# A change to a kernel

A Trainium2 kernel in raw Bass. Each change is traced through the code before it is run; then its result is given, and at the end why.

## The inputs

From the reference program:

~~~python
kernel_name = 'mk_decoder_postln_d1_seqx_r8_1c3205'
~~~

The reference program's inputs, by name, type and shape:

~~~text
x: float32 [4, 256, 256]
ctx_512: float32 [4, 256, 64]
L0_attn_W_qkv: float32 [256, 768]
L0_attn_W_out: float32 [256, 256]
L0_attn_b_out: float32 [256]
L0_xattn_Wq: float32 [64, 64]
L0_xattn_Wk: float32 [64, 64]
L0_xattn_gamma_raw: float32 []
L0_ffn_gate_w: float32 [8, 256]
L0_ffn_w_gate: float32 [8, 128, 256]
L0_ffn_w_up: float32 [8, 128, 256]
L0_ffn_w_down: float32 [8, 256, 128]
L0_ffn_sh_gate: float32 [256, 256]
L0_ffn_sh_up: float32 [256, 256]
L0_ffn_sh_down: float32 [256, 256]
L0_ffn_se_gate_w: float32 [1, 256]
~~~

## The kernel

This version passes the check below. Parts that the changes do not touch are left out, as marked.

~~~python
from contextlib import ExitStack
import concourse.bass as bass
from concourse import mybir
F32 = mybir.dt.float32
BF16 = mybir.dt.bfloat16
I32 = mybir.dt.int32
U32 = mybir.dt.uint32
ALU = mybir.AluOpType
ACT = mybir.ActivationFunctionType
AX = mybir.AxisListType
P = 128
FP8_MAX = 448.0
LN_EPS = 1e-5
TOP_K_RATIO = 0.3
E4M3_LEAST_NORMAL = 2.0 ** -6
E4M3_ROUNDER = 1.5 * 2.0 ** 20
EXPONENT_BITS = 0x7F800000
LOWEST = -3.0e38
WARM = 9
def decoder_layer(nc, x, ctx_512, W_qkv, W_out, b_out, Wq, Wk, gamma_raw, gate_w, w_gate, w_up, w_down,
                  sh_gate, sh_up, sh_down, se_gate_w, out):
    B, S, C = x.shape
    TOK = B * S
    NT = TOK // P
    QT = S // P
    KC = C // P
    NH = 16
    HD = C // NH
    HG = P // HD
    D = ctx_512.shape[2]
    SIM_HEADS = 4
    SIM_SCALE = 1.0 / ((D // SIM_HEADS) ** 0.5 * SIM_HEADS)
    TOPK = max(1, int(S * TOP_K_RATIO))
    ROUNDS = (TOPK + 7) // 8
    NE, HM, _ = w_gate.shape
    HS = sh_gate.shape[0]
    NS = HS // P
    NF = NE + NS
    NW = NE + 1
    SLOT = 32
    NG = NH // 4
    ER = 8
    NSF = KC * QT * HG // 2
    assert HM == P and QT == 2 and KC == 2 and D == 64
    es = ExitStack()
    with es:
        def sb(name, shape, dt=F32):
            return es.enter_context(nc.sbuf_tensor(name, shape, dt))
        def sem(name):
            return es.enter_context(nc.semaphore(name))
# ... lines 51 to 62 left out
        gw_nat = sb("gw_nat", [NW, C])
# ... lines 64 to 67 left out
        headmask = sb("headmask", [P, HG])
# ... lines 69 to 76 left out
        sim = sb("sim", [P, NT, S])
# ... lines 78 to 95 left out
        k8 = sb("k8", [P, KC, S], BF16)
        q8 = sb("q8", [P, 2, KC, S], BF16)
        kmask = sb("kmask", [P, 2, NH, S], BF16)
# ... lines 99 to 137 left out
        comb_dram = nc.dram_tensor("comb_dram", (B, NW, S), F32, kind="Internal").ap()
        bank = {n: es.enter_context(nc.psum_tensor(n, [P, 512], F32))
# ... lines 140 to 142 left out
        place, count = {}, {n: 0 for n in bank}
        def plan(key, name):
            place[key] = (name, count[name])
            count[name] += 1
        four = ("AV0", "AV1", "MG", "MU")
        NWT = 3 * KC * NF // 4
        NWG = 2 * KC * NF // 4
# ... lines 150 to 156 left out
        plan(("cq", 0, 1), "SA0")
        plan(("cq", 1, 1), "ST0")
        plan(("sim", 2), "ST0")
        plan(("sim", 3), "ST0")
        early = [("xt", 0), ("xt", 1), ("qk", 0), ("qk", 1), ("xt", 2), ("xt", 3)]
        early += [("qk", n) for n in range(2, 8)] + [("v", n) for n in range(4)] + [("wt", n) for n in range(NWG)]
        for n, key in enumerate(early):
            plan(key, four[n % 4])
        for n in range(4):
            plan(("mx", n), "ST1")
        for b in range(B):
            for h in range(NH):
                plan(("st", b, h), ("ST0", "ST1")[h % 2])
            plan(("av", b, 0), "AV0")
# ... lines 171 to 196 left out
        def begin_fill(pe, key):
            name, n = place[key]
            assert emitted[name] == n, (key, name)
            emitted[name] += 1
            if n:
                pe.wait_ge(emptied[name], n)
            return bank[name]
        def end_fill(ins, key):
            ins.then_inc(filled[place[key][0]], 1)
        def full(eng, key):
            name, n = place[key]
            eng.wait_ge(filled[name], n + 1)
            return bank[name]
        def release(ins, key):
            ins.then_inc(emptied[place[key][0]], 1)
        def read_out(eng, key):
            name, n = place[key]
            eng.wait_ge(emptied[name], n + 1)
# ... lines 215 to 217 left out
        ld_wg, ld_wu, ld_wd, ld_gw, ld_wout = sem("ld_wg"), sem("ld_wu"), sem("ld_wd"), sem("ld_gw"), sem("ld_wout")
# ... lines 219 to 227 left out
        km_done = [sem(f"kmask{g}_done") for g in range(KC)]
# ... lines 229 to 241 left out
        NP2 = NF // 2
# ... lines 243 to 246 left out
        def _(sp):
# ... lines 248 to 260 left out
            sp.dma_start(wg_nat[:, 0:NE, :], w_gate.rearrange("e h c -> h e c")).then_inc(ld_wg, 16)
            sp.dma_start(wg_nat[:, NE:NF, :], sh_gate.rearrange("(s h) c -> h s c", h=P)).then_inc(ld_wg, 16)
            sp.dma_start(wu_nat[:, 0:NE, :], w_up.rearrange("e h c -> h e c")).then_inc(ld_wu, 16)
            sp.dma_start(wu_nat[:, NE:NF, :], sh_up.rearrange("(s h) c -> h s c", h=P)).then_inc(ld_wu, 16)
            for k in range(KC):
                sp.dma_start(wd_nat[:, k, 0:NE, :], w_down[:, k * P:(k + 1) * P, :].rearrange("e c h -> c e h")).then_inc(ld_wd, 16)
                sp.dma_start(wd_nat[:, k, NE:NF, :], sh_down[k * P:(k + 1) * P, :].rearrange("c (s h) -> c s h", h=P)).then_inc(ld_wd, 16)
            sp.dma_start(gw_nat[0:NE, :], gate_w).then_inc(ld_gw, 16)
            sp.dma_start(gw_nat[NE:NW, :], se_gate_w).then_inc(ld_gw, 16)
# ... lines 270 to 334 left out
            def inv_std(i, n, first=0, last=QT):
                pool.wait_ge(ve_s[i], n)
                pool.tensor_tensor(rstd[:, i, first:last], vare[:, i, first:last], halfneg[:, first:last], ALU.pow).then_inc(rstd_s[i], 1)
# ... lines 338 to 381 left out
        def _(act):
            def context_across(hf):
                src = full(act, ("ct", hf))
                release(act.copy(ctxT[0:D, hf * 512:(hf + 1) * 512], src[0:D, :]), ("ct", hf))
            def context_qk(hf):
                for kind in range(2):
                    src = full(act, ("cq", kind, hf))
                    release(act.copy(qkcT[:, kind, hf * 512:(hf + 1) * 512], src[:, :]), ("cq", kind, hf))
            def similarities(b):
                src = full(act, ("sim", b))
                release(act.mul(sim[:, QT * b:QT * (b + 1), :], src[:, :].rearrange("p (t s) -> p t s", t=QT), SIM_SCALE), ("sim", b))
            def x_across(n):
                src = full(act, ("xt", n))
                release(act.copy(xT[:, n % 2, (n // 2) * 512:(n // 2 + 1) * 512], src[:, :]), ("xt", n))
            def qk_out(n):
                hf, kind, g = n // 4, (n // 2) % 2, n % 2
                src = full(act, ("qk", n))
                release(act.copy(qkraw[:, kind, g, hf * 512:(hf + 1) * 512], src[:, :]), ("qk", n))
            def tanh_sim(b):
                read_out(act, ("sim", b))
                if b >= 1:
                    act.wait_ge(adj_done, QT * b)
                act.activation(sig[:, :, :], sim[:, QT * b:QT * (b + 1), :], ACT.Tanh, scale=0.5).then_inc(tanh_done, 1)
            def scale_qkv(b, kind):
                act.wait_ge(scales_done, 2 if kind < 2 else 3)
                if b >= 1:
                    act.wait_ge(quantized[kind], b)
                src = qkraw[:, kind, :, b * S:(b + 1) * S] if kind < 2 else vraw[:, QT * b:QT * (b + 1), :]
                act.activation(qs[:, kind, :].rearrange("p (t s) -> p t s", t=2), src, ACT.Copy,
                               scale=inv3[:, kind:kind + 1]).then_inc(scaled[kind], 1)
            def weights_out(n):
                src = full(act, ("wt", n))
                dst = (place_t[:, 0:KC * NF * P], place_t[:, KC * NF * P:2 * KC * NF * P],
                       wdT[:].rearrange("p f c -> p (f c)"))[n // (NWT // 3)]
                m = n % (NWT // 3)
                release(act.copy(dst[:, m * 512:(m + 1) * 512], src[:, :]), ("wt", n))
            def values_out(n):
                src = full(act, ("v", n))
                release(act.copy(vraw[:, 2 * n:2 * n + 2, :], src[:, :].rearrange("p (t c) -> p t c", t=2)), ("v", n))
            def spread_keys(b, g, first=0, last=HG):
                if first == 0:
                    act.wait_ge(consts, 9)
                    act.wait_ge(quantized[1], b + 1)
                    if b >= 2:
                        full(act, ("st", b - 2, NH - 1))
                for h in range(first, last):
                    act.activation(kmask[:, b % 2, g * HG + h, :], k8[:, g, :], ACT.Copy,
                                   scale=headmask[:, h:h + 1]).then_inc(km_done[g], 1)
            def exponentials(b, first, last):
                for h in range(first, last):
                    src = full(act, ("st", b, h))
                    grp = (b * NH + h) // 4 - ER // 4
                    if grp >= 0 and grp % 2 == 0:
                        act.wait_ge(av_half, grp // 2 + 1)
                    elif grp >= 0:
                        full(act, ("av", grp // NG, grp % NG // 2))
                    release(act.activation(expo[:, h % ER, :, :], src[:, :].rearrange("p (t s) -> p t s", t=QT), ACT.Exp,
                                           scale=cexp[:, 0:1]), ("st", b, h))
            def attended(b, i):
                src = full(act, ("av", b, i))
                if b >= 1 and i == 0:
                    full(act, ("avt", b - 1, QT - 1))
                release(act.copy(avT[:, 2 * i:2 * i + 2, :], src[:, :].rearrange("p (g s) -> p g s", g=2)), ("av", b, i))
            def attention_across(b):
                src = full(act, ("aT", b))
                if b >= 1:
                    full(act, ("op", b - 1))
                release(act.copy(aT[:, :, :], src[:, :].rearrange("p (k s) -> p k s", k=KC)), ("aT", b))
            def silus(b, f):
                n = b * NP2 + f
                src = full(act, ("g", b, f))
                if n >= 2:
                    read_out(act, ("u", (n - 2) // NP2, (n - 2) % NP2))
                release(act.activation(silu[:, n % 2, :, :], src[:, :].rearrange("p (f s) -> p f s", f=2),
                                       ACT.Silu), ("g", b, f))
# ... lines 457 to 479 left out
            for n in range(1, 4):
                values_out(n)
            context_qk(1)
            scale_qkv(1, 1)
            spread_keys(0, 1)
            similarities(2)
            similarities(3)
            weights_out(0)
            weights_out(1)
# ... lines 489 to 496 left out
            for n in range(6, NWG):
                weights_out(n)
            scale_qkv(1, 2)
            spread_keys(1, 1, 0, 2)
            exponentials(0, 0, 4)
            spread_keys(1, 1, 2, 5)
            exponentials(0, 4, 8)
            spread_keys(1, 1, 5, HG)
            exponentials(0, 8, 12)
            attended(0, 0)
            exponentials(0, 12, NH)
            attended(0, 1)
            for b in range(B):
# ... lines 510 to 516 left out
                if b == 0:
                    src = full(act, ("gw",))
                    release(act.copy(gwT[:, :, :], src[:, 0:KC * 16].rearrange("p (k n) -> p k n", k=KC)[:, :, 0:NW]), ("gw",))
                    weights_out(NWG)
                    weights_out(NWG + 1)
                if second:
                    scale_qkv(b + 2, 0)
                if nxt:
                    exponentials(b + 1, 4, 8)
                    tanh_sim(b + 1)
                if second:
                    scale_qkv(b + 2, 2)
                if b == 0:
                    weights_out(NWG + 2)
                if nxt:
                    exponentials(b + 1, 8, 12)
                    attended(b + 1, 0)
                if b == 0:
                    weights_out(NWG + 3)
                    weights_out(NWG + 4)
                if second and b > 0:
                    spread_keys(b + 2, 0, 0, 4)
                src = full(act, ("x2t", b))
                release(act.copy(x2T[:, b % 2, :, :], src[:, :].rearrange("p (k s) -> p k s", k=KC)), ("x2t", b))
                if nxt:
                    exponentials(b + 1, 12, NH)
                act.wait_ge(rarg_done, 2 * (b + 1))
                act.activation(rtanh[:, :, :], rarg[:, :, :], ACT.Tanh, scale=0.5).then_inc(rtanh_done, 1)
                if second and b > 0:
# ... lines 546 to 560 left out
        def _(dve):
            steps = [0]
            def step(ins):
                ins.then_inc(dve_step, 1)
                steps[0] += 1
                return steps[0]
            def after(n):
                dve.wait_ge(dve_step, n)
            dve.memset(warm[:], 0.0).then_inc(warm_set, 1)
            for e in range(NE):
                dve.memset(iota[:, e:e + 1], float(e))
            def topk_rounds(b, first, last):
                base = b * (4 * ROUNDS - 2)
                if first == 0:
                    read_out(dve, ("sim", b))
                    if b >= 1:
                        dve.wait_ge(adj_done, QT * b)
                for r in range(first, last):
                    for t in range(QT):
                        if r > 0:
                            dve.wait_ge(topk_step, base + 4 * (r - 1) + 3 + t)
                        src = work[:, t, :] if r else sim[:, QT * b + t, :]
                        dve.max(top8[:, t, :], src).then_inc(topk_step, 1)
                    if r + 1 < ROUNDS:
                        for t in range(QT):
                            dve.wait_ge(topk_step, base + 4 * r + 1 + t)
                            src = work[:, t, :] if r else sim[:, QT * b + t, :]
                            dve.match_replace(work[:, t, :], top8[:, t, :], src, LOWEST).then_inc(topk_step, 1)
            def adjacency(b):
                dve.wait_ge(tanh_done, b + 1)
                after(gamma_step)
                n = step(dve.tensor_scalar(sig[:, :, :], sig[:, :, :], gam[:, 3:4], gam[:, 3:4], ALU.mult, ALU.add))
                dve.wait_ge(topk_step, (b + 1) * (4 * ROUNDS - 2))
                after(n)
                least = (TOPK - 1) % 8
                for t in range(QT):
                    dve.scalar_tensor_tensor(out=adj[:, t, :], in0=sim[:, QT * b + t, :], scalar=top8[:, t, least:least + 1],
                                             in1=sig[:, t, :], op0=ALU.is_ge, op1=ALU.mult).then_inc(adj_done, 1)
            def adjacency_sum(b):
                src = full(dve, ("at", b))
                release(dve.tensor_tensor(adjs[:, :, :], src[:, :].rearrange("p (t s) -> p t s", t=QT),
                                          adj[:, :, :], ALU.add), ("at", b))
            def gamma_factors():
                dve.wait_ge(gate_exp, 1)
                n = step(dve.tensor_scalar(gam[:, 1:2], gam[:, 0:1], 1.0, None, ALU.add))
                after(n)
                n = step(dve.reciprocal(gam[:, 2:3], gam[:, 1:2]))
                after(n)
                step(dve.tensor_scalar(gam[:, 3:4], gam[:, 2:3], 0.25, None, ALU.mult))
                return step(dve.tensor_scalar(gam[:, 4:5], gam[:, 2:3], -1.0, 2.0, ALU.mult, ALU.add))
            def x_across(n):
                src = full(dve, ("xt", n))
                release(dve.tensor_copy(xT[:, n % 2, (n // 2) * 512:(n // 2 + 1) * 512], src[:, :]), ("xt", n))
            def abs_max(kind, j, key, src):
                read_out(dve, key)
                return step(dve.tensor_reduce(amax[:, kind, j:j + 1], src, AX.X, ALU.max, apply_absolute_value=True))
            def rounders(b, kind):
                dve.wait_ge(scaled[kind], b + 1)
                n = step(dve.tensor_scalar(qm[:, kind, :].bitcast(I32), qs[:, kind, :].bitcast(I32), EXPONENT_BITS, None,
                                           ALU.bitwise_and))
                after(n)
                dve.tensor_scalar(qm[:, kind, :], qm[:, kind, :], E4M3_LEAST_NORMAL, E4M3_ROUNDER,
                                  ALU.max, ALU.mult).then_inc(rounders_done[kind], 1)
            def quantize_first():
                rounders(0, 1)
                rounders(0, 0)
                dve.wait_ge(rounders_done[1], 1)
                n = step(dve.tensor_tensor(qs[:, 1, :], qs[:, 1, :], qm[:, 1, :], ALU.add))
                after(n)
                dve.tensor_tensor(k8[:, :, :], qs[:, 1, :].rearrange("p (k s) -> p k s", k=KC),
                                  qm[:, 1, :].rearrange("p (k s) -> p k s", k=KC), ALU.subtract).then_inc(quantized[1], 1)
            def spread_keys(b, first, last):
                dve.wait_ge(consts, 9)
                dve.wait_ge(quantized[1], b + 1)
                if b >= 2:
                    full(dve, ("st", b - 2, NH - 1))
                for h in range(first, last):
                    dve.tensor_scalar(kmask[:, b % 2, h, :], k8[:, 0, :], headmask[:, h:h + 1], None,
                                      ALU.mult).then_inc(km_done[0], 1)
            def row_maxima(b, first, last):
                for i in range(first, last):
                    g, t, hp = i // (2 * HG // 2), (i // (HG // 2)) % 2, i % (HG // 2)
                    h = g * HG + 2 * hp
                    src = full(dve, ("s", b, i))
                    release(dve.tensor_reduce(negm[:, t, h:h + 2], src[:, :].rearrange("p (h s) -> p h s", h=2), AX.X,
                                              ALU.max, negate=True), ("s", b, i))
            def split_maxima(b):
                read_out(dve, ("s", b, NSF - 1))
                read_out(dve, ("s", b, NSF - 2))
                if b >= 1:
                    full(dve, ("mT", b - 1))
                dve.tensor_copy(mparts[:, :, 0:NH], negm[:, :, :]).then_inc(mparts_done, 1)
                dve.wait_ge(mparts_done, 2 * b + 1)
                dve.tensor_tensor(mparts[:, :, NH:2 * NH], negm[:, :, :], mparts[:, :, 0:NH], ALU.subtract).then_inc(mparts_done, 1)
            def maxima_across(b):
                src = full(dve, ("mT", b))
                if b >= 2:
                    full(dve, ("st", b - 2, NH - 1))
                release(dve.tensor_copy(mT[:, b % 2, :], src[:, 0:S // 2].bitcast(BF16)), ("mT", b))
            def statistics(i, src, tiles=range(QT)):
                for t in tiles:
                    n = step(dve.bn_stats(stats[:, i, t, :], src[:, t, :]))
                for t in tiles:
                    after(n - tiles[-1] + t)
                    m = step(dve.bn_aggr(mv[:, i, t, :], stats[:, i, t, :]))
                after(m)
                dve.tensor_scalar(vare[:, i, tiles[0]:tiles[-1] + 1], mv[:, i, tiles[0]:tiles[-1] + 1, 1], LN_EPS, None,
                                  ALU.add).then_inc(ve_s[i], 1)
            def heads_out(b):
                for t in range(QT):
                    src = full(dve, ("avt", b, t))[:, :].rearrange("p (h s) -> p h s", h=NH)
                    n = step(dve.reciprocal(rsum[:, t, :], src[:, :, HD]))
                    after(n)
                    n = step(dve.tensor_scalar(rsum[:, t, :], rsum[:, t, :], scale3[:, 2:3], None, ALU.mult))
                    after(n)
                    if b >= 1 and t == 0:
                        full(dve, ("aT", b - 1))
                    release(dve.tensor_tensor(attn[:, t, :].rearrange("p (h d) -> p h d", h=NH), src[:, :, 0:HD],
                                              rsum[:, t, :].unsqueeze(2).broadcast_to((P, NH, HD)), ALU.mult), ("avt", b, t))
            def residual1(b):
                src = full(dve, ("op", b))
                dve.wait_ge(bias_added, NT)
                if b >= 1:
                    dve.wait_ge(yo_done, QT * (b - 1) + (b + 1 < B))
                release(dve.tensor_tensor(pre1[:, :, :], src[:, :].rearrange("p (t c) -> p t c", t=QT),
                                          x_sb[:, QT * b:QT * (b + 1), :], ALU.add), ("op", b))
                read_out(dve, ("op", b))
                statistics(0, pre1)
# ... lines 689 to 700 left out
            def norm2(b):
                dve.wait_ge(rstd_s[1], b + 1)
                for t in range(QT):
                    dve.tensor_scalar(x2[:, b % 2, t, :], pre2[:, t, :], mv[:, 1, t, 0:1], rstd[:, 1, t:t + 1],
                                      ALU.subtract, ALU.mult).then_inc(x2_done, 1)
            def hidden(b, f):
                n = b * NP2 + f
                dve.wait_ge(emptied["MG"], place[("g", b, f)][1] + 1)
                if n >= 2:
                    dve.wait_ge(hid_done, n - 1)
                src = full(dve, ("u", b, f))
                release(dve.tensor_tensor(hid1[:, n % 2, :, :], src[:, :].rearrange("p (f s) -> p f s", f=2),
                                          silu[:, n % 2, :, :], ALU.mult), ("u", b, f))
            def experts_out(b, t):
                src = full(dve, ("y", b, t))
                release(dve.tensor_tensor(pre1[:, t, :], src[:, 0:C], x2[:, b % 2, t, :], ALU.add), ("y", b, t))
                read_out(dve, ("y", b, t))
                statistics(2, pre1, [t])
                dve.wait_ge(rstd_s[2], QT * b + t + 1)
                if b >= 2:
                    dve.wait_ge(out_done[b % 2], 16 * QT * (b // 2))
                dve.tensor_scalar(yo[:, b % 2, t, :], pre1[:, t, :], mv[:, 2, t, 0:1], rstd[:, 2, t:t + 1],
                                  ALU.subtract, ALU.mult).then_inc(yo_done, 1)
            def router_scores(b):
                src = full(dve, ("rt", b))[:, 0:QT * 16].rearrange("p (t n) -> p t n", t=QT)
                release(dve.tensor_copy(rsc[:, :, :], src[:, :, 0:NW]), ("rt", b))
                read_out(dve, ("rt", b))
                for t in range(QT):
                    n = step(dve.max(rtop[:, t, :], rsc[:, t, 0:NE]))
                dve.tensor_copy(rarg[:, :, 1], rsc[:, :, NE]).then_inc(rarg_done, 1)
                after(n)
                dve.tensor_tensor(rarg[:, :, 0], rtop[:, :, 0], rtop[:, :, 1], ALU.subtract).then_inc(rarg_done, 1)
                for t in range(QT):
                    n = step(dve.max_index(ridx[:, t, :], rtop[:, t, :], rsc[:, t, 0:NE]))
                after(n)
                return step(dve.tensor_copy(ridf[:, :, :], ridx[:, :, 0:2]))
            def router_weights(b, found):
                dve.wait_ge(rtanh_done, b + 1)
                dve.tensor_scalar(rw[:, :, :], rtanh[:, :, :], 0.5, 0.5, ALU.mult, ALU.add)
                n = step(dve.tensor_scalar(rw2[:, :, 0], rtanh[:, :, 0], -0.5, 0.5, ALU.mult, ALU.add))
                after(found)
                after(n)
                for t in range(QT):
                    for j in range(2):
                        w = rw[:, t, 0:1] if j == 0 else rw2[:, t, 0:1]
                        n = step(dve.tensor_scalar(hot[:, t, j, :], iota[:, :], ridf[:, t, j:j + 1], w, ALU.is_equal, ALU.mult))
                after(n)
                if b >= 1:
                    full(dve, ("cT", b - 1))
                dve.tensor_copy(comb[:, :, NE], rw[:, :, 1]).then_inc(comb_done, 1)
                dve.tensor_tensor(comb[:, :, 0:NE], hot[:, :, 0, :], hot[:, :, 1, :], ALU.add).then_inc(comb_done, 1)
# ... lines 752 to 765 left out
            read_out(dve, ("mx", 0))
            dve.tensor_scalar(gdiag[:, :], ident[0:2, 0:2], gmax[:, 0:1], None, ALU.mult).then_inc(gmax_done, 1)
            m = abs_max(2, 0, ("v", 0), vraw[:, 0:2, :].rearrange("p t c -> p (t c)"))
            src = full(dve, ("mx", 1))
# ... lines 770 to 773 left out
            after(n)
            dve.tensor_scalar(cexp[:, :], cexp[:, :], scale3[:, 1:2], None, ALU.mult).then_inc(scales_done, 1)
            quantize_first()
            spread_keys(0, 0, 4)
            m = abs_max(2, 1, ("v", 1), vraw[:, 2:4, :].rearrange("p t c -> p (t c)"))
            m = abs_max(2, 2, ("v", 2), vraw[:, 4:6, :].rearrange("p t c -> p (t c)"))
            row_maxima(0, 0, 1)
            m = abs_max(2, 3, ("v", 3), vraw[:, 6:8, :].rearrange("p t c -> p (t c)"))
            after(m)
            dve.tensor_reduce(amax3[:, 2:3], amax[:, 2, :], AX.X, ALU.max).then_inc(amax_done, 1)
            spread_keys(0, 4, HG)
            row_maxima(0, 1, 2)
            src = full(dve, ("mx", 2))
            release(dve.tensor_reduce(gmaxv[:, :], src[0:1, 0:P], AX.X, ALU.max), ("mx", 2))
# ... lines 788 to 790 left out
            release(dve.tensor_scalar(scale3[:, 2:3], src[:, 0:1], 1.0 / FP8_MAX, None, ALU.mult), ("mx", 3))
            read_out(dve, ("mx", 3))
            dve.reciprocal(inv3[:, 2:3], scale3[:, 2:3]).then_inc(scales_done, 1)
            row_maxima(0, 3, 7)
            rounders(0, 2)
            rounders(1, 0)
            row_maxima(0, 7, NSF)
            split_maxima(0)
            maxima_across(0)
            rounders(1, 2)
            row_maxima(1, 0, NSF)
            split_maxima(1)
            topk_rounds(0, 6, 7)
            maxima_across(1)
            for b in range(B):
                nxt, second, before = b + 1 < B, b + 2 < B, b > 0
                cuts = (0, 1, 5) if b == 0 else (0, 4, 6)
                if before and nxt:
                    maxima_across(b + 1)
                if nxt:
                    heads_out(b)
                if second:
                    rounders(b + 2, 1)
                if b == 0:
                    topk_rounds(0, 7, ROUNDS)
                    adjacency(0)
                if nxt:
                    topk_rounds(b + 1, cuts[0], cuts[1])
                    if before:
# ... lines 820 to 825 left out
                norm2(b)
                if second:
                    rounders(b + 2, 2)
                if not nxt:
                    experts_out(b - 1, 0)
                if b == 0:
                    spread_keys(b + 2, 0, HG)
                found = router_scores(b)
                if nxt:
                    topk_rounds(b + 1, cuts[1], cuts[1] + 1)
                router_weights(b, found)
                if before:
                    experts_out(b - 1, 1)
                if nxt:
                    topk_rounds(b + 1, cuts[1] + 1, cuts[2])
                for f in range(NP2):
                    if second:
                        row_maxima(b + 2, cuts_s[2 * f], cuts_s[2 * f + 1])
                    hidden(b, f)
                    if second:
                        row_maxima(b + 2, cuts_s[2 * f + 1], cuts_s[2 * f + 2])
                    elif nxt and f == 2:
                        topk_rounds(b + 1, cuts[2], ROUNDS)
                        adjacency(b + 1)
                        heads_out(b + 1)
                    elif nxt and f == NP2 - 1:
                        residual1(b + 1)
                    if second and f + 1 < NP2:
# ... lines 854 to 861 left out
        def _(pe):
            def transposes(key, pieces):
                dst = begin_fill(pe, key)
                for put, src in pieces:
                    ins = pe.transpose(put(dst), src, ident[0:src.shape[0], 0:src.shape[0]])
                end_fill(ins, key)
            def context_across(hf):
                pe.wait_ge(ld_ctx[hf], 16)
                transposes(("ct", hf), [(lambda d, j=j: d[0:D, j * P:(j + 1) * P], ctx_sb[:, 4 * hf + j, :]) for j in range(4)])
            def context_qk(hf):
                read_out(pe, ("ct", hf))
                for kind in range(2):
                    dst = begin_fill(pe, ("cq", kind, hf))
                    end_fill(pe.matmul(dst[:, :], wcT[:, kind, :], ctxT[:, hf * 512:(hf + 1) * 512], start=True, stop=True), ("cq", kind, hf))
            def similarities(b):
                read_out(pe, ("cq", 1, b // 2))
                read_out(pe, ("cq", 0, b // 2))
                dst = begin_fill(pe, ("sim", b))
                for t in range(QT):
                    tok = (QT * b + t) * P
                    ins = pe.matmul(dst[:, t * S:(t + 1) * S], qkcT[:, 0, tok:tok + P], qkcT[:, 1, b * S:(b + 1) * S], start=True, stop=True)
                end_fill(ins, ("sim", b))
            def x_across(n):
                pe.wait_ge(ld_x[n // 2], 16)
                transposes(("xt", n), [(lambda d, j=j: d[:, j * P:(j + 1) * P],
                                        x_sb[:, 4 * (n // 2) + j, (n % 2) * P:(n % 2 + 1) * P]) for j in range(4)])
# ... lines 888 to 897 left out
            def values(n):
                if n == 0:
                    pe.wait_ge(ld_wv, 16)
                dst = begin_fill(pe, ("v", n))
                for i in range(2):
                    tok = (2 * n + i) * P
                    for k in range(KC):
                        ins = pe.matmul(dst[:, i * C:(i + 1) * C], xT[:, k, tok:tok + P], wqkv[:, k, 2 * C:3 * C],
                                        start=(k == 0), stop=(k == KC - 1))
                end_fill(ins, ("v", n))
            def weights_across(n):
                which, pieces = n // (NWT // 3), []
                if n % (NWT // 3) == 0:
                    pe.wait_ge((ld_wg, ld_wu, ld_wd)[which], 64 if which == 2 else 32)
                for j in range(4):
                    s = 4 * (n % (NWT // 3)) + j
                    if which < 2:
                        src = (wg_nat, wu_nat)[which][:, s % NF, (s // NF) * P:(s // NF + 1) * P]
                    else:
                        src = wd_nat[:, s % KC, s // KC, :]
                    pieces.append((lambda d, j=j: d[:, j * P:(j + 1) * P], src))
                transposes(("wt", n), pieces)
            def adjacency_transposes(b):
                pe.wait_ge(adj_done, QT * (b + 1))
                transposes(("at", b), [(lambda d, i=i, j=j: d[:, i * S + j * P:i * S + (j + 1) * P], adj[:, j, i * P:(i + 1) * P])
                                       for i in range(QT) for j in range(QT)])
            def query_scores(b, first, last):
                if first == 0:
                    pe.wait_ge(quantized[0], b + 1)
                for i in range(first, last):
                    g, t, hp = i // (2 * HG // 2), (i // (HG // 2)) % 2, i % (HG // 2)
                    if t == 0:
                        pe.wait_ge(km_done[g], HG * b + 2 * hp + 2)
                    h = g * HG + 2 * hp
                    dst = begin_fill(pe, ("s", b, i))
                    end_fill(pe.matmul(dst[:, :], q8[:, b % 2, g, t * P:(t + 1) * P], kmask[:, b % 2, h:h + 2, :],
                                       start=True, stop=True), ("s", b, i))
            def maxima_across(b):
                pe.wait_ge(mparts_done, 2 * (b + 1))
                pe.wait_ge(consts, 9)
                dst = begin_fill(pe, ("mT", b))
                for t in range(QT):
                    ins = pe.transpose(dst[:, t * P // 2:(t + 1) * P // 2].bitcast(BF16), mparts[:, t, :], identb[:, :])
                end_fill(ins, ("mT", b))
            def key_scores(b, h):
                dst = begin_fill(pe, ("st", b, h))
                for t in range(QT):
                    pe.matmul(dst[:, t * S:(t + 1) * S], kmask[:, b % 2, h, t * P:(t + 1) * P], q8[:, b % 2, h // HG, :],
                              start=True, stop=False)
                    ins = pe.matmul(dst[:, t * S:(t + 1) * S], sel[:, h, :], mT[:, b % 2, :], start=False, stop=True)
                end_fill(ins, ("st", b, h))
            def attend(b, grp):
                key = ("av", b, grp // 2)
                dst = begin_fill(pe, key) if grp % 2 == 0 else bank[place[key][0]]
                if grp == 0:
                    pe.wait_ge(quantized[2], b + 1)
                for h in range(4 * grp + 2, 4 * grp + 4):
                    read_out(pe, ("st", b, h))
                for t in range(QT):
                    for j in range(4):
                        h = 4 * grp + j
                        ins = pe.matmul(dst[SLOT * j:SLOT * (j + 1), (grp % 2) * S:(grp % 2 + 1) * S], v8[:, b % 2, t, h, :],
                                        expo[:, h % ER, t, :], start=(t == 0), stop=(t == QT - 1))
                if grp % 2:
                    end_fill(ins, key)
                else:
                    ins.then_inc(av_half, 1)
            def heads_across(b):
                read_out(pe, ("av", b, 1))
                for t in range(QT):
                    transposes(("avt", b, t), [(lambda d, g=g: d[:, g * P:(g + 1) * P], avT[:, g, t * P:(t + 1) * P])
                                               for g in range(NG)])
            def attention_across(b):
                for t in range(QT):
                    read_out(pe, ("avt", b, t))
                transposes(("aT", b), [(lambda d, k=k, t=t: d[:, k * S + t * P:k * S + (t + 1) * P], attn[:, t, k * P:(k + 1) * P])
                                       for k in range(KC) for t in range(QT)])
            def project(b):
                read_out(pe, ("aT", b))
                pe.wait_ge(ld_wout, 16)
                dst = begin_fill(pe, ("op", b))
                for t in range(QT):
                    for k in range(KC):
                        ins = pe.matmul(dst[:, t * C:(t + 1) * C], aT[:, k, t * P:(t + 1) * P], wout[:, k, :],
                                        start=(k == 0), stop=(k == KC - 1))
                end_fill(ins, ("op", b))
            def experts_in(b, f, name, w):
                dst = begin_fill(pe, (name, b, f))
                for i in range(2):
                    for k in range(KC):
                        ins = pe.matmul(dst[:, i * S:(i + 1) * S], w[:, k, 2 * f + i, :], x2T[:, b % 2, k, :],
                                        start=(k == 0), stop=(k == KC - 1))
                end_fill(ins, (name, b, f))
            def experts_out(b, t, first, last):
                key = ("y", b, t)
                dst = begin_fill(pe, key) if first == 0 else bank[place[key][0]]
                if b == 0 and t == 0 and first == 0:
                    read_out(pe, ("wt", NWT - 1))
                    read_out(pe, ("wt", NWT - 2))
                for f in range(2 * first, 2 * last):
                    if t == 0 and f % 2 == 0:
                        pe.wait_ge(hid_done, NP2 * b + f // 2 + 1)
                    ins = pe.matmul(dst[:, 0:C], hid[:, f, t * P:(t + 1) * P], wdT[:, f, :],
                                    start=(f == 0), stop=(f == NF - 1))
                if last == NP2:
                    end_fill(ins, key)
            def tokens_across(b):
                pe.wait_ge(x2_done, QT * (b + 1))
                transposes(("x2t", b), [(lambda d, k=k, t=t: d[:, k * S + t * P:k * S + (t + 1) * P], x2[:, b % 2, t, k * P:(k + 1) * P])
                                        for k in range(KC) for t in range(QT)])
            def route(b):
                read_out(pe, ("x2t", b))
                dst = begin_fill(pe, ("rt", b))
                for t in range(QT):
                    for k in range(KC):
                        ins = pe.matmul(dst[:, t * 16:t * 16 + NW], x2T[:, b % 2, k, t * P:(t + 1) * P], gwT[:, k, :],
                                        start=(k == 0), stop=(k == KC - 1))
                end_fill(ins, ("rt", b))
            def route_across(b):
                pe.wait_ge(comb_done, 2 * (b + 1))
                transposes(("cT", b), [(lambda d, t=t: d[0:NW, t * P:(t + 1) * P], comb[:, t, :]) for t in range(QT)])
            def great_transpose(n, src):
                pe.wait_ge(amax_done, n // 2 + 1)
                dst = begin_fill(pe, ("mx", n))
                end_fill(pe.transpose(dst[0:src.shape[1], 0:P], src, ident[:, :]), ("mx", n))
# ... lines 1023 to 1055 left out
            read_out(pe, ("mx", 2))
            dst = begin_fill(pe, ("mx", 3))
            end_fill(pe.matmul(dst[:, 0:1], ones[0:1, :], gmaxv[:, :], start=True, stop=True), ("mx", 3))
            similarities(3)
            for n in range(NWG):
                weights_across(n)
                query_scores(0, 3 + n, 4 + n)
            query_scores(0, 3 + NWG, NSF)
            maxima_across(0)
            for n in range(NWG):
                read_out(pe, ("wt", n))
# ... lines 1067 to 1074 left out
            maxima_across(1)
            for b in range(B):
                nxt, second, before = b + 1 < B, b + 2 < B, b > 0
                def scores_by_keys(grp):
                    if nxt:
                        for j in range(4):
                            key_scores(b + 1, 4 * grp + j)
                def filling(n):
                    if before:
                        experts_out(b - 1, n // 2, (0, 3)[n % 2], (3, NP2)[n % 2])
                    elif n == 0:
                        pe.wait_ge(ld_gw, 32)
                        transposes(("gw",), [(lambda d, k=k: d[:, k * 16:k * 16 + NW], gw_nat[:, k * P:(k + 1) * P]) for k in range(KC)])
                        weights_across(NWG)
                    else:
                        for m in range(NWG + n, NWT if n == 3 else NWG + n + 1):
                            weights_across(m)
                if nxt:
                    heads_across(b)
                if before and nxt:
                    maxima_across(b + 1)
                filling(0)
                if nxt:
                    read_out(pe, ("mT", b + 1))
                scores_by_keys(0)
                if nxt:
                    attention_across(b)
                filling(1)
                scores_by_keys(1)
                if nxt:
                    project(b)
                    adjacency_transposes(b)
                if nxt:
                    attend(b + 1, 0)
                filling(2)
                scores_by_keys(2)
                if nxt:
                    attend(b + 1, 1)
                filling(3)
                tokens_across(b)
                scores_by_keys(3)
                if b == 0:
                    read_out(pe, ("gw",))
                route(b)
                if nxt:
                    attend(b + 1, 2)
                    attend(b + 1, 3)
                for f in range(NP2):
# ... lines 1123 to 1136 left out
                        attention_across(b + 1)
                    if not nxt and f >= 2:
                        for t in range(QT):
                            experts_out(b, t, f - 2, f - 1)
            for f in range(NP2 - 2, NP2):
                for t in range(QT):
                    experts_out(B - 1, t, f, f + 1)
_INS = ['x', 'ctx_512', 'L0_attn_W_qkv', 'L0_attn_W_out', 'L0_attn_b_out', 'L0_xattn_Wq', 'L0_xattn_Wk',
        'L0_xattn_gamma_raw', 'L0_ffn_gate_w', 'L0_ffn_w_gate', 'L0_ffn_w_up', 'L0_ffn_w_down',
        'L0_ffn_sh_gate', 'L0_ffn_sh_up', 'L0_ffn_sh_down', 'L0_ffn_se_gate_w']
_OUTS = [((4, 256, 256), 'float32')]
def kernel(**inputs):
# ... lines 1149 to 1154 left out
    for name in _INS:
        a = _np.ascontiguousarray(inputs[name])
        arrays[f"in_{name}_dram"] = a
        args.append(nc.dram_tensor(f"in_{name}_dram", a.shape, _mybir.dt.from_np(a.dtype), kind="ExternalInput").ap())
    for i, (shape, dtype) in enumerate(_OUTS):
        dt = _mybir.dt.from_np(_np.dtype(dtype))
        args.append(nc.dram_tensor(f"out_{i}_dram", shape, dt, kind="ExternalOutput").ap())
# ... lines 1162 to 1165 left out
~~~

## The check

Each version is built for the chip and then run in the instruction-level simulator with its race detector on. The run must end, and the outputs must be finite and agree with the reference within bounds. A version can fail by a data race, a semaphore race, a deadlock, NaN or inf, wrong values, a read of memory that it has not written, or a refusal by the build. The simulator fills memory that was never written with NaN and refuses most reads of bytes that still belong to an earlier tile.

## Change 1, to the kernel above

~~~diff
--- before.py
+++ after.py
@@ -157,13 +157,13 @@
         plan(("cq", 0, 1), "SA0")
         plan(("cq", 1, 1), "ST0")
         plan(("sim", 2), "ST0")
-        plan(("sim", 3), "ST0")
         early = [("xt", 0), ("xt", 1), ("qk", 0), ("qk", 1), ("xt", 2), ("xt", 3)]
         early += [("qk", n) for n in range(2, 8)] + [("v", n) for n in range(4)] + [("wt", n) for n in range(NWG)]
         for n, key in enumerate(early):
             plan(key, four[n % 4])
         for n in range(4):
             plan(("mx", n), "ST1")
+        plan(("sim", 3), "ST1")
         for b in range(B):
             for h in range(NH):
                 plan(("st", b, h), ("ST0", "ST1")[h % 2])
@@ -480,9 +480,10 @@
             for n in range(1, 4):
                 values_out(n)
             context_qk(1)
+            spread_keys(0, 1, 0, 4)
+            similarities(2)
             scale_qkv(1, 1)
-            spread_keys(0, 1)
-            similarities(2)
+            spread_keys(0, 1, 4, HG)
             similarities(3)
             weights_out(0)
             weights_out(1)
@@ -497,12 +498,7 @@
             for n in range(6, NWG):
                 weights_out(n)
             scale_qkv(1, 2)
-            spread_keys(1, 1, 0, 2)
-            exponentials(0, 0, 4)
-            spread_keys(1, 1, 2, 5)
-            exponentials(0, 4, 8)
-            spread_keys(1, 1, 5, HG)
-            exponentials(0, 8, 12)
+            exponentials(0, 0, 12)
             attended(0, 0)
             exponentials(0, 12, NH)
             attended(0, 1)
@@ -518,7 +514,6 @@
                     src = full(act, ("gw",))
                     release(act.copy(gwT[:, :, :], src[:, 0:KC * 16].rearrange("p (k n) -> p k n", k=KC)[:, :, 0:NW]), ("gw",))
                     weights_out(NWG)
-                    weights_out(NWG + 1)
                 if second:
                     scale_qkv(b + 2, 0)
                 if nxt:
@@ -527,19 +522,22 @@
                 if second:
                     scale_qkv(b + 2, 2)
                 if b == 0:
-                    weights_out(NWG + 2)
+                    weights_out(NWG + 1)
                 if nxt:
                     exponentials(b + 1, 8, 12)
                     attended(b + 1, 0)
                 if b == 0:
+                    weights_out(NWG + 2)
+                if second and b > 0:
+                    spread_keys(b + 2, 0, 0, 4)
+                if b == 0:
+                    exponentials(b + 1, 12, 14)
                     weights_out(NWG + 3)
                     weights_out(NWG + 4)
-                if second and b > 0:
-                    spread_keys(b + 2, 0, 0, 4)
                 src = full(act, ("x2t", b))
                 release(act.copy(x2T[:, b % 2, :, :], src[:, :].rearrange("p (k s) -> p k s", k=KC)), ("x2t", b))
                 if nxt:
-                    exponentials(b + 1, 12, NH)
+                    exponentials(b + 1, 14 if b == 0 else 12, NH)
                 act.wait_ge(rarg_done, 2 * (b + 1))
                 act.activation(rtanh[:, :, :], rarg[:, :, :], ACT.Tanh, scale=0.5).then_inc(rtanh_done, 1)
                 if second and b > 0:
@@ -629,14 +627,14 @@
                 after(n)
                 dve.tensor_tensor(k8[:, :, :], qs[:, 1, :].rearrange("p (k s) -> p k s", k=KC),
                                   qm[:, 1, :].rearrange("p (k s) -> p k s", k=KC), ALU.subtract).then_inc(quantized[1], 1)
-            def spread_keys(b, first, last):
+            def spread_keys(b, g, first, last):
                 dve.wait_ge(consts, 9)
                 dve.wait_ge(quantized[1], b + 1)
                 if b >= 2:
                     full(dve, ("st", b - 2, NH - 1))
                 for h in range(first, last):
-                    dve.tensor_scalar(kmask[:, b % 2, h, :], k8[:, 0, :], headmask[:, h:h + 1], None,
-                                      ALU.mult).then_inc(km_done[0], 1)
+                    dve.tensor_scalar(kmask[:, b % 2, g * HG + h, :], k8[:, g, :], headmask[:, h:h + 1], None,
+                                      ALU.mult).then_inc(km_done[g], 1)
             def row_maxima(b, first, last):
                 for i in range(first, last):
                     g, t, hp = i // (2 * HG // 2), (i // (HG // 2)) % 2, i % (HG // 2)
@@ -774,14 +772,14 @@
             after(n)
             dve.tensor_scalar(cexp[:, :], cexp[:, :], scale3[:, 1:2], None, ALU.mult).then_inc(scales_done, 1)
             quantize_first()
-            spread_keys(0, 0, 4)
+            spread_keys(0, 0, 0, 4)
             m = abs_max(2, 1, ("v", 1), vraw[:, 2:4, :].rearrange("p t c -> p (t c)"))
             m = abs_max(2, 2, ("v", 2), vraw[:, 4:6, :].rearrange("p t c -> p (t c)"))
             row_maxima(0, 0, 1)
             m = abs_max(2, 3, ("v", 3), vraw[:, 6:8, :].rearrange("p t c -> p (t c)"))
             after(m)
             dve.tensor_reduce(amax3[:, 2:3], amax[:, 2, :], AX.X, ALU.max).then_inc(amax_done, 1)
-            spread_keys(0, 4, HG)
+            spread_keys(0, 0, 4, HG)
             row_maxima(0, 1, 2)
             src = full(dve, ("mx", 2))
             release(dve.tensor_reduce(gmaxv[:, :], src[0:1, 0:P], AX.X, ALU.max), ("mx", 2))
@@ -791,29 +789,30 @@
             release(dve.tensor_scalar(scale3[:, 2:3], src[:, 0:1], 1.0 / FP8_MAX, None, ALU.mult), ("mx", 3))
             read_out(dve, ("mx", 3))
             dve.reciprocal(inv3[:, 2:3], scale3[:, 2:3]).then_inc(scales_done, 1)
-            row_maxima(0, 3, 7)
-            rounders(0, 2)
+            row_maxima(0, 3, 10)
             rounders(1, 0)
-            row_maxima(0, 7, NSF)
+            row_maxima(0, 10, NSF)
             split_maxima(0)
             maxima_across(0)
-            rounders(1, 2)
-            row_maxima(1, 0, NSF)
+            rounders(0, 2)
+            spread_keys(1, 1, 0, HG)
+            for n in range(4):
+                row_maxima(1, 4 * n, 4 * n + 4)
+                topk_rounds(0, 6 + n, 7 + n)
+                if n == 0:
+                    rounders(1, 2)
+            adjacency(0)
             split_maxima(1)
-            topk_rounds(0, 6, 7)
             maxima_across(1)
             for b in range(B):
                 nxt, second, before = b + 1 < B, b + 2 < B, b > 0
-                cuts = (0, 1, 5) if b == 0 else (0, 4, 6)
+                cuts = (0, 2, 5) if b == 0 else (0, 4, 6)
                 if before and nxt:
                     maxima_across(b + 1)
                 if nxt:
                     heads_out(b)
                 if second:
                     rounders(b + 2, 1)
-                if b == 0:
-                    topk_rounds(0, 7, ROUNDS)
-                    adjacency(0)
                 if nxt:
                     topk_rounds(b + 1, cuts[0], cuts[1])
                     if before:
@@ -826,16 +825,16 @@
                 norm2(b)
                 if second:
                     rounders(b + 2, 2)
-                if not nxt:
-                    experts_out(b - 1, 0)
+                if before:
+                    if not nxt:
+                        experts_out(b - 1, 0)
+                    experts_out(b - 1, 1)
                 if b == 0:
-                    spread_keys(b + 2, 0, HG)
+                    spread_keys(b + 2, 0, 0, HG)
+                if nxt:
+                    topk_rounds(b + 1, cuts[1], cuts[1] + 1)
                 found = router_scores(b)
-                if nxt:
-                    topk_rounds(b + 1, cuts[1], cuts[1] + 1)
                 router_weights(b, found)
-                if before:
-                    experts_out(b - 1, 1)
                 if nxt:
                     topk_rounds(b + 1, cuts[1] + 1, cuts[2])
                 for f in range(NP2):
@@ -844,10 +843,13 @@
                     hidden(b, f)
                     if second:
                         row_maxima(b + 2, cuts_s[2 * f + 1], cuts_s[2 * f + 2])
+                    elif nxt and f < 2:
+                        topk_rounds(b + 1, cuts[2] + f, cuts[2] + f + 1)
                     elif nxt and f == 2:
-                        topk_rounds(b + 1, cuts[2], ROUNDS)
+                        heads_out(b + 1)
+                    elif nxt and f == 3:
+                        topk_rounds(b + 1, cuts[2] + 2, ROUNDS)
                         adjacency(b + 1)
-                        heads_out(b + 1)
                     elif nxt and f == NP2 - 1:
                         residual1(b + 1)
                     if second and f + 1 < NP2:
@@ -994,12 +996,12 @@
                 if b == 0 and t == 0 and first == 0:
                     read_out(pe, ("wt", NWT - 1))
                     read_out(pe, ("wt", NWT - 2))
-                for f in range(2 * first, 2 * last):
+                for f in range(first, last):
                     if t == 0 and f % 2 == 0:
                         pe.wait_ge(hid_done, NP2 * b + f // 2 + 1)
                     ins = pe.matmul(dst[:, 0:C], hid[:, f, t * P:(t + 1) * P], wdT[:, f, :],
                                     start=(f == 0), stop=(f == NF - 1))
-                if last == NP2:
+                if last == NF:
                     end_fill(ins, key)
             def tokens_across(b):
                 pe.wait_ge(x2_done, QT * (b + 1))
@@ -1056,11 +1058,12 @@
             read_out(pe, ("mx", 2))
             dst = begin_fill(pe, ("mx", 3))
             end_fill(pe.matmul(dst[:, 0:1], ones[0:1, :], gmaxv[:, :], start=True, stop=True), ("mx", 3))
+            query_scores(0, 3, 4)
             similarities(3)
             for n in range(NWG):
                 weights_across(n)
-                query_scores(0, 3 + n, 4 + n)
-            query_scores(0, 3 + NWG, NSF)
+                query_scores(0, 4 + n, 5 + n)
+            query_scores(0, 4 + NWG, NSF)
             maxima_across(0)
             for n in range(NWG):
                 read_out(pe, ("wt", n))
@@ -1075,45 +1078,43 @@
             maxima_across(1)
             for b in range(B):
                 nxt, second, before = b + 1 < B, b + 2 < B, b > 0
-                def scores_by_keys(grp):
-                    if nxt:
-                        for j in range(4):
-                            key_scores(b + 1, 4 * grp + j)
-                def filling(n):
-                    if before:
-                        experts_out(b - 1, n // 2, (0, 3)[n % 2], (3, NP2)[n % 2])
-                    elif n == 0:
-                        pe.wait_ge(ld_gw, 32)
-                        transposes(("gw",), [(lambda d, k=k: d[:, k * 16:k * 16 + NW], gw_nat[:, k * P:(k + 1) * P]) for k in range(KC)])
-                        weights_across(NWG)
-                    else:
-                        for m in range(NWG + n, NWT if n == 3 else NWG + n + 1):
-                            weights_across(m)
+                def scores_and_filling(grp):
+                    for h in range(4 * grp, 4 * grp + 4):
+                        if nxt:
+                            key_scores(b + 1, h)
+                        if before:
+                            for m in range(QT * NF * h // NH, QT * NF * (h + 1) // NH):
+                                experts_out(b - 1, m // NF, m % NF, m % NF + 1)
+                    if not before:
+                        if grp == 0:
+                            pe.wait_ge(ld_gw, 32)
+                            transposes(("gw",), [(lambda d, k=k: d[:, k * 16:k * 16 + NW], gw_nat[:, k * P:(k + 1) * P]) for k in range(KC)])
+                            weights_across(NWG)
+                        else:
+                            for m in range(NWG + grp, NWT if grp == 3 else NWG + grp + 1):
+                                weights_across(m)
                 if nxt:
                     heads_across(b)
                 if before and nxt:
                     maxima_across(b + 1)
-                filling(0)
                 if nxt:
                     read_out(pe, ("mT", b + 1))
-                scores_by_keys(0)
+                scores_and_filling(0)
                 if nxt:
                     attention_across(b)
-                filling(1)
-                scores_by_keys(1)
+                scores_and_filling(1)
                 if nxt:
                     project(b)
                     adjacency_transposes(b)
-                if nxt:
                     attend(b + 1, 0)
-                filling(2)
-                scores_by_keys(2)
+                scores_and_filling(2)
                 if nxt:
                     attend(b + 1, 1)
-                filling(3)
-                tokens_across(b)
-                scores_by_keys(3)
+                if before:
+                    tokens_across(b)
+                scores_and_filling(3)
                 if b == 0:
+                    tokens_across(b)
                     read_out(pe, ("gw",))
                 route(b)
                 if nxt:
@@ -1137,10 +1138,10 @@
                         attention_across(b + 1)
                     if not nxt and f >= 2:
                         for t in range(QT):
-                            experts_out(b, t, f - 2, f - 1)
+                            experts_out(b, t, 2 * f - 4, 2 * f - 2)
             for f in range(NP2 - 2, NP2):
                 for t in range(QT):
-                    experts_out(B - 1, t, f, f + 1)
+                    experts_out(B - 1, t, 2 * f, 2 * f + 2)
 _INS = ['x', 'ctx_512', 'L0_attn_W_qkv', 'L0_attn_W_out', 'L0_attn_b_out', 'L0_xattn_Wq', 'L0_xattn_Wk',
         'L0_xattn_gamma_raw', 'L0_ffn_gate_w', 'L0_ffn_w_gate', 'L0_ffn_w_up', 'L0_ffn_w_down',
         'L0_ffn_sh_gate', 'L0_ffn_sh_up', 'L0_ffn_sh_down', 'L0_ffn_se_gate_w']
~~~

### Trace

1. The hunks in order.
- Plan: `("sim", 3)` moves from bank ST0 to ST1, after the four `mx` entries.
- ACT prologue: `spread_keys(0, 1)` is cut at head 4, with `similarities(2)` and `scale_qkv(1, 1)` reordered around it.
- ACT: `spread_keys(1, 1)` is removed between the exponentials.
- ACT batch loop: `wt` copies are shifted and `exponentials(1, 12..16)` is cut at 14.
- DVE `spread_keys` gains `g`, indexing `kmask`, `k8` and `km_done[g]`; its callers follow.
- DVE prologue: `rounders(0, 2)` is later, `spread_keys(1, 1, 0, HG)` is added, and top-k rounds 6..9 and `adjacency(0)` come before `split_maxima(1)`.
- DVE loop: `cuts`, and `experts_out(b - 1, 1)` before `router_scores`; last-batch top-k is spread over f.
- PE `experts_out` counts single f; `query_scores` is shifted by one.
- PE `scores_and_filling` replaces two helpers; `tokens_across` is placed by `before`.

2. Constants. HD=16, HG=8, NSF=16, TOPK=76, ROUNDS=10. ACT copies `wt` up to NWG+4, so NWT-NWG=5, NF=10, NP2=5, NWG=10, NWT=15.

3. Bank ST1. `begin_fill` asserts `emitted[name] == n`. PE emits mx 3, then `query_scores(0, 3, 4)`, then `similarities(3)`, matching the plan; `st(0, 1)` follows in both. Filling sim 3 waits for mx 3 to be emptied, which DVE does at `release(dve.tensor_scalar(scale3[:, 2:3]...` . Does DVE reach that without sim 3? It needs mx 2 and early score rows, none behind sim 3. The inserted score i=3 waits `km_done[0] >= 8`, met by DVE heads 0..7 before mx 2. The s banks are in omitted plan lines; rows 0 and 1 are reduced before mx 2 and the omitted lines 788-790 must hold row 2.

4. ACT prologue. `spread_keys(0, 1, 4, HG)` skips the waits, but the 0..4 call on the same in-order queue made them. Could `similarities(2)` ahead of `scale_qkv(1, 1)` block? PE's `similarities(2)` lies in lines left out, yet it shared ST0 in order with sim 3, so it precedes the printed `read_out(pe, ("mx", 2))` or is among the lines just before it. It needs `context_qk(1)`, already issued. DVE needs the scaled keys only for `rounders(1, 1)`, absent from the printed prologue and so in left-out lines, where any position must already follow `quantize_first`.

5. `km_done[1]` now has two writers: ACT for batch 0, DVE for batch 1. Can batch 1's increments meet a batch 0 wait? DVE waits `quantized[1] >= 2`. That second count means the single `k8` was overwritten, which must follow the batch 0 readers on both engines; the overwriting wait is left out. `km_done[0]` already mixed DVE (batches 0 and 2) with ACT under the same rule. PE's batch 1 waits run `8*1+2` to 16 and need all eight ACT counts plus DVE's. `kmask[:, 1, 8..15]` is a first use of slot 1. Operands are SBUF with a [P,1] scalar, legal on VectorE.

6. Does DVE starve by placing `rounders(0, 2)` after `maxima_across(0)`? ACT's `scale_qkv(1, 2)` waits `quantized[2] >= 1`, after `weights_out(9)`. PE `weights_across(9)` reuses the bank of wt 5, so scores 13..15 need `weights_out(5)`, issued before that scale. Hence row maxima 0..15, the split and mT(0) complete without it. ACT lines 489-496 and the pool order are left out; a stall would need the pool to quantize (0,2) ahead of (1,1) and ACT to wait for batch 1 keys before `weights_out(5)`. Nothing printed shows that.

7. Then `spread_keys(1, 1)` follows `rounders(0, 2)` on DVE, so even a pool holding (0,2) first is freed before DVE waits for `quantized[1]`. `rounders(1, 2)` comes after row maxima 0..3 of batch 1; its ACT scale precedes the exponentials. Scores for rows 8..15 need `km_done[1]` up to 16, which DVE has issued before reducing anything in batch 1.

8. Top-k. Batch 0: rounds 6,7,8,9, then adjacency; its wait is `topk_step >= 38`, and 4*10-2=38. Batch 1: `(0,2)`, `(2,3)`, `(3,5)`, with cut 5 unchanged for the omitted f-loop. Batch 3 at b=2: 0..4, 4, 5, then f=0 gives 6, f=1 gives 7, f=3 gives 8 and 9. No round is skipped or repeated. `adjacency(0)` needs `tanh_done >= 1` and `gamma_step`; `tanh_sim(0)` is not in the printed ACT lines, so its place is hidden. `gamma_step` must be set in left-out lines before `adjacency(0)`, since nothing printed sets it.

9. `adjacency(3)` is now after `hidden(2, 3)`. PE's batch 3 adjacency transposes are in lines left out. `heads_out(3)` remains at f=2, and `project(3)` must follow it through attention, so a PE transpose beside the projection would be late enough. No printed wait closes a cycle.

10. PE experts. At b>=1, head h covers m from `20*h//16` to `20*(h+1)//16`: h=0 gives 0, h=7 gives 8 and 9 (ends y0), h=8 gives 10 (begins y1), h=15 gives 18 and 19 (ends y1). `last == NF` fires at f=9. For odd f no wait is made, but f-1 made it. Interleaved key scores go to ST0/ST1, so their start flags clear other banks; the Trainium skill's PSUM page gives the bank as the zero region. Tail: b=3 runs 0..2, 2..4, 4..6 in the f loop, then 6..8 and 8..10: ten f.

11. `tokens_across(b)` now begins while y1 is open. Could x2t wait on y1's bank? Formerly DVE released y1 only after `router_scores(b)`, which needs rt and so x2t; sharing a bank after y1 would have blocked already. So x2t and rt sit elsewhere.

12. Cycle test at b=1: DVE waits y(0,1) before routing. PE ends it after key scores 15, needing exponential 13. ACT issues 12..15 after the x2t copy, which needs `tokens_across(1)`, which PE places before group 3, and `norm2(1)`, which DVE places before `experts_out`. No wait goes back to `router_scores`. `rarg_done` is waited for only after the exponentials. The earlier `experts_out(b - 1, 0)` needs key score 7, hence exponential 5, also upstream.

13. Pool. `experts_out` waits `rstd_s[2]`. The pool's order is omitted, but formerly t=1's power ran before the f loop's `hidden`; expert-weighting work depends on `hidden`, so it lies later in the pool queue. `pre1[:, 1, :]` is rewritten after norm2, the same point at which batch 3 formerly rewrote `pre1[:, 0, :]`.

14. b=0 trip. PE: st 0..3, gw, wt10, aT, st 4..7, wt11, project, st 8..11, wt12, attend, st 12..15, wt13, wt14, x2t. ACT: exponentials 0..3 (must be in omitted lines), gw, wt10, 4..7, wt11, 8..11, attended, wt12, 12 and 13, wt13, wt14, x2t, 14 and 15. Score 15 needs exponential 13, issued before wt13. This is exactly why the cut is at 14; no cycle. Non-ST fills keep their relative order.

15. Weighing: no fault follows from the printed lines. The riskiest access is DVE's early wait on y1 before routing; it closes by `if before: tokens_across(b)` ahead of group 3. The remaining risk is a stall through omitted pool or ACT order. The forecast is a pass.

Verdict before the run: it passes the check (chance of passing: 80 in 100).

### Result

The version passed the check.

## Why change 1 passed

A near version deadlocked:

~~~text
DeadlockException: Deadlock detected!
simulate(): machine quiescent with 32 timeline(s) still parked — deadlock:
  core 0 I-1106: parked on SemWait { wait: SyncWait { sync_type: semaphore, id: 105, ant_name: Some("filled_AV1"), wait_mode: sem_ge_imm, wait_value: Some(10), wait_reg: None }, receive_overhead_ns: 11 }
  core 0 I-184: parked on SemWait { wait: SyncWait { sync_type: semaphore, id: 155, ant_name: Some("var_eps0_done"), wait_mode: sem_ge_imm, wait_value: Some(1), wait_reg: None }, receive_overhead_ns: 35 }
[cut]
~~~

From that version to this one:

~~~diff
--- before.py
+++ after.py
@@ -515,5 +515,4 @@
                     release(act.copy(gwT[:, :, :], src[:, 0:KC * 16].rearrange("p (k n) -> p k n", k=KC)[:, :, 0:NW]), ("gw",))
                     weights_out(NWG)
-                    weights_out(NWG + 1)
                 if second:
                     scale_qkv(b + 2, 0)
@@ -524,15 +523,16 @@
                     scale_qkv(b + 2, 2)
                 if b == 0:
-                    weights_out(NWG + 2)
+                    weights_out(NWG + 1)
                 if nxt:
                     exponentials(b + 1, 8, 12)
                     attended(b + 1, 0)
                 if b == 0:
-                    weights_out(NWG + 3)
-                    weights_out(NWG + 4)
+                    weights_out(NWG + 2)
                 if second and b > 0:
                     spread_keys(b + 2, 0, 0, 4)
                 if b == 0:
                     exponentials(b + 1, 12, 14)
+                    weights_out(NWG + 3)
+                    weights_out(NWG + 4)
                 src = full(act, ("x2t", b))
                 release(act.copy(x2T[:, b % 2, :, :], src[:, :].rearrange("p (k s) -> p k s", k=KC)), ("x2t", b))
~~~

The easiest place to break is batch 0 on ACT against PE. `scores_and_filling` now emits each weight transpose after its four key scores; the kernel before the change ran `filling(1)` before `scores_by_keys(1)`, which protected the old ACT order. Key scores alternate between ST0 and ST1, so score 6 needs exponential 4 released and score 7 needs exponential 5. PE therefore emits the `NWG + 1` transpose only after ACT reaches those exponentials. The new order keeps this: `weights_out(NWG + 1)` follows `exponentials(b + 1, 4, 8)`.

The near version called `weights_out(NWG + 1)` straight after `weights_out(NWG)`, before those exponentials. ACT waited for a fill that PE would issue only after score 7, and PE waited for ST0 to be emptied by exponential 4. For the wait on `filled_AV1` for 10, the message names no engine, and the bank's plan line is left out. The same inversion stood for `NWG + 2` (score 10 needs exponential 8) and for `NWG + 3` and `NWG + 4` (score 14 needs exponential 12), hence the move behind `exponentials(b + 1, 12, 14)`. The rule comes from the code: `begin_fill` waits on `emptied`, `full` on `filled`. That these later inversions would also stop it was not run.

On a chip. No chip run of this version is shown, and a pass in the simulator leaves that open.

The trace in hindsight. The forecast was right. Step 14 decided it: it walked batch 0 on PE and ACT and closed the last pair with "Score 15 needs exponential 13, issued before wt13", which recounts correctly. Its list also places wt11 after exponentials 4..7 and wt12 after 8..11, though it does not spell out those two dependencies. Step 15 ranked the y1 wait as riskiest, while the near run broke at the weight copies. Steps 3, 4, 6, 8, 9 and 13 rested partly on left-out lines; step 13's pool order was a guess. The pass settles their doubts about stalls for the simulator only.

To carry over. When a producer's fills are moved behind other work in its in-order program, check that the consumer's copies move behind the releases which that work waits for; walk both queues together through the two-bank reuse.
